# A change to a kernel

A Trainium2 kernel in raw Bass. Each change is traced through the code before it is run; then its result is given, and at the end why.

## The inputs

From the reference program:

~~~python
kernel_name = 'mk_seq_postln_d1_jaxref_r4_f0de2a'
~~~

The reference program's inputs, by name, type and shape:

~~~text
L0_attn_x: float32 [4, 1024, 256]
L0_attn_time_decay: float32 [256]
L0_attn_time_mix_k: float32 [256]
L0_attn_time_mix_v: float32 [256]
L0_attn_time_mix_r: float32 [256]
L0_attn_time_mix_g: float32 [256]
L0_attn_W_r: float32 [256, 256]
L0_attn_W_k: float32 [256, 256]
L0_attn_W_v: float32 [256, 256]
L0_attn_W_g: float32 [256, 256]
L0_attn_W_o: float32 [256, 256]
L0_attn_ln_gamma: float32 [256]
L0_attn_ln_beta: float32 [256]
L0_ffn_w_gate: float32 [704, 256]
L0_ffn_w_up: float32 [704, 256]
L0_ffn_w_down: float32 [256, 704]
~~~

## The kernel

This version passes the check below. Parts that the changes do not touch are left out, as marked.

~~~python
from contextlib import ExitStack
import concourse.bass as bass
from concourse import mybir
F32 = mybir.dt.float32
F32R = mybir.dt.float32r
I32 = mybir.dt.int32
ALU = mybir.AluOpType
ACT = mybir.ActivationFunctionType
AX = mybir.AxisListType
P = 128
B, T, C = 4, 1024, 256
HEADS, D = 16, 16
HID = 704
BLK = 16
KC = C // P
TPB = T // P
MID = P // 2 - 1
NH = (HID + P - 1) // P
HPAD = NH * P
HH = HID // 2
QUADS = HEADS // 4
EPS = 1e-5
TWO_UP = 0x40800000
ROUND_UP = 0x0B400000
ROUND = 1.5 * 2.0 ** 22
BELOW = 1.0 - 2.0 ** -23
R, V, G, K = range(4)
XR = 8
SAFE_DECAY = 1.0
SCAN = 6
FFN = 1
LAG_MAX = 7 + FFN
TAB, LN, LN2, QN = 11, 8, 4, 7
class Tile:
    def __init__(self, b, c, back=0):
        self.b, self.c, self.back = b, c, back
    def count(self, per_tile, more):
        value = self.affine(per_tile * TPB, per_tile * self.c + more)
        return min(value, per_tile * B * TPB) if isinstance(value, int) else value
    def first(self):
        return isinstance(self.b, int) and self.b == 0 and self.c == 0
    def affine(self, per_batch, more):
        return self.b * per_batch + (more + per_batch * self.back)
def wait(eng, sem, value):
    if isinstance(value, int) and value <= 0:
        return
    eng.wait_ge(sem, value)
def tile_at(b, c):
    def tile(lag):
        if isinstance(b, int):
            g = b * TPB + c - lag
            return Tile(g // TPB, g % TPB) if 0 <= g < B * TPB else None
        return Tile(b, (c - lag) % TPB, (c - lag) // TPB)
    return tile
def run_tiles(eng, step, looped, ahead=0, early=None):
    def whole(tile, c=None):
        step(tile)
        if early and c is not None:
            early(c)
# ... lines 60 to 71 left out
def turn_at(stage, general):
    return 0 if general else (2, 3, 4)[stage]
def either_path(eng, flag, run):
    too_fast = eng.value_load(flag[0:1, 0:1], min_val=0, max_val=1)
    with eng.If(too_fast == 0):
        run(False)
    with eng.If(too_fast == 1):
        run(True)
def build(nc, x, time_decay, mix_k, mix_v, mix_r, mix_g, w_r, w_k, w_v, w_g, w_o, gamma, beta,
          w_gate, w_up, w_down, out):
    with ExitStack() as ctx:
        def sb(name, shape, dt=F32):
            return ctx.enter_context(nc.sbuf_tensor(name, shape, dt))[:]
        def sem(name):
            return ctx.enter_context(nc.semaphore(name))
        bank = [ctx.enter_context(nc.psum_tensor(f"bank{i}", [P, 512], F32))[:] for i in range(8)]
        B_T, B_PA, B_PB, B_S0, B_S1, B_O, B_GATE, B_UP = bank
        w_bank = (B_GATE, B_UP)
        s_bank = (B_PA, B_PB, B_S0, B_S1)
        ident = sb("ident", [P, P])
        block = sb("block", [P, P])
# ... lines 93 to 112 left out
        half_decay = sb("half_decay", [P, KC, 2 * D])
        gamma_b = sb("gamma_b", [P, C])
        beta_b = sb("beta_b", [P, C])
        proj_t = sb("proj_t", [P, 5, KC, C])
        late = sb("late", [P, 4 * HID + HH])
        gu_in = late[:, 0:2 * NH * C].rearrange("p (i j c) -> p i j c", i=2, j=NH)
# ... lines 119 to 147 left out
        state = sb("state", [P, 2, KC, 2 * D])
        attn = sb("attn", [P, 2, KC, P])
        u1 = sb("u1", [P, C])
        u = sb("u", [P, C])
        x1 = sb("x1", [P, TPB, C])
# ... lines 153 to 157 left out
        stats = sb("stats", [P, 3, 6])
        mv = sb("mv", [P, 3, 2])
        veps = sb("veps", [P, 3])
        rstd = sb("rstd", [P, 3])
# ... lines 162 to 190 left out
        x_tr, r_v_done, g_k_done, v_tr, s_done = (sem("x_tr"), sem("r_v_done"), sem("g_k_done"),
                                                 sem("v_tr"), sem("s_done"))
        o_done, u_done, wo_done, xq_tr, gu_done = (sem("o_done"), sem("u_done"), sem("wo_done"),
                                                  sem("xq_tr"), sem("gu_done"))
        h_tr, down_done = sem("h_tr"), sem("down_done")
# ... lines 196 to 200 left out
        x_mean, y_mean = sem("x_mean"), sem("y_mean")
        s_moved, sig_ready, xq_t_ready, h_t_ready = (sem("s_moved"), sem("sig_ready"),
                                                    sem("xq_t_ready"), sem("h_t_ready"))
        s_masked, gate_pow_ready, rstd_ready, rstd2_ready = (
            sem("s_masked"), sem("gate_pow_ready"), sem("rstd_ready"), sem("rstd2_ready"))
        xb_ready, state_ready, xq_ready, hq_ready = (sem("xb_ready"), sem("state_ready"),
                                                    sem("xq_ready"), sem("hq_ready"))
        shifted, mixed, kd_ready, attn_ready, s_added, s_half_ready = (
            sem("shifted"), sem("mixed"), sem("kd_ready"), sem("attn_ready"), sem("s_added"),
            sem("s_half_ready"))
        ln_step, xquant_step, hid_step, hquant_step, ln2_step = (
            sem("ln_step"), sem("xquant_step"), sem("hid_step"), sem("hquant_step"), sem("ln2_step"))
        y_ready, xq_copied = sem("y_ready"), sem("xq_copied")
        gu_hi_ready, gu_lo_ready = sem("gu_hi_ready"), sem("gu_lo_ready")
# ... lines 215 to 218 left out
        def heads(ap):
            return bass.AP(tensor=ap.tensor, offset=ap.offset,
                           ap=[list(ap.ap[0]), [4 * D, HEADS // 2], [3 * D, 2], [1, D]])
        def kd_pair(slot, pair):
            a = kd[:, slot, 64 * pair:64 * pair + 64]
            return bass.AP(tensor=a.tensor, offset=a.offset,
                           ap=[list(a.ap[0]), [3 * D, 2], [1, D]])
        def blocks(ap, n):
            return ap.rearrange("p (a k) -> p a k", a=n)
        def per_block(ap, n):
            return ap[:, 0:n].unsqueeze(2).broadcast_to([ap.shape[0], n, BLK])
# ... lines 230 to 237 left out
        def _(sp):
# ... lines 239 to 242 left out
            sp.dma_start(td, time_decay.rearrange("(k p) -> p k", p=P),
                         allow_slow_non_contiguous=True).then_inc(small_in, 16)
            sp.dma_start(gamma_b, gamma.partition_broadcast(P)).then_inc(small_in, 16)
            sp.dma_start(beta_b, beta.partition_broadcast(P)).then_inc(small_in, 16)
            for c in range(2):
# ... lines 248 to 257 left out
            def step(tile):
                t = tile(-2)
                if t is not None:
                    wait(sp, xb_ready, t.count(1, 1 - XR))
                    sp.dma_start(x_tok[:, t.c, :], x_rows[t.count(1, 0)]).then_inc(x_in[t.c], 16)
                t = tile(7 + FFN)
                if t is not None:
                    wait(sp, y_ready, t.count(1, 1))
                    sp.dma_start(out_rows[t.count(1, 0)], y_out[:, t.c % 2, :]
                                 ).then_inc(y_stored[t.c % 2], 16)
# ... lines 268 to 271 left out
        def _(pool):
# ... lines 273 to 290 left out
            def rstd_of(t, i, general):
                wait(pool, ln_step if i < 2 else ln2_step, t.count(LN if i < 2 else LN2,
                                                                  (3, 8, 4)[i]))
                if i:
# ... lines 295 to 297 left out
                if i:
                    ready = x_norm_ready if i == 1 else rstd2_ready
                    wait(pool, (rstd_ready, x_rstd, y_rstd)[i], t.count(1, 1))
                    if general:
                        g.tensor_tensor(nmr[:, i:i + 1], mv[:, i, 0:1], rstd[:, i:i + 1], ALU.mult
                                        ).then_inc((rstd_ready, x_mean, y_mean)[i], 1)
                        wait(pool, (rstd_ready, x_mean, y_mean)[i], t.count(1, 1))
                        g.tensor_tensor(nmr[:, i:i + 1], nmr[:, i:i + 1], minus, ALU.mult
                                        ).then_inc(ready, 1)
                    else:
                        g.tensor_scalar(nmr[:, i:i + 1], mv[:, i, 0:1], rstd[:, i:i + 1], -1.0,
                                        ALU.mult, ALU.mult).then_inc(ready, 1)
            def mask(t, q):
                wait(pool, s_moved, t.count(QUADS, q + 1))
                a = scores[:, t.c % 2, 4 * q:4 * q + 4, :]
                g.affine_select(out=a, in_=a, compare_op=ALU.is_ge, fill=0.0, base=0,
                                pattern=[[0, 4], [1, P]], channel_multiplier=-1
                                ).then_inc(s_masked, 1)
            def scale_x(t, general):
                if t is not None:
                    wait(pool, xquant_step, t.count(QN, QN))
                    wait(pool, xq_tr, t.count(1, 1 - (2 if general else TPB)))
                    nb = C // BLK
                    g.tensor_tensor(blocks(xq[:, t.c], nb), blocks(x_grid, nb),
                                    per_block(x_scale, nb), ALU.mult).then_inc(xq_ready, 1)
            def step(tile, general):
# ... lines 324 to 343 left out
                if t is not None:
                    wait(pool, x_in[t.c], t.affine(16, 16))
                    wait(pool, ln_step, t.count(LN, 5 - 2 * LN))
                    g.tensor_tensor(xb[:, t.c % 2], x_tok[:, t.c], beta_b, ALU.add
                                    ).then_inc(xb_ready, 1)
# ... lines 349 to 368 left out
            def dequantize(n):
                w = pieces[n]
                rows, cols = w.shape
                a = q_grid[0:rows, n % 2, 0:cols]
                pool.wait_ge(q_step[n % 2], QN * (n // 2 + 1))
                nb = cols // BLK
                g.tensor_tensor(blocks(w, nb), blocks(a, nb),
                                per_block(q_scale[0:rows, n % 4], nb), ALU.mult).then_inc(q_ready, 1)
            def pad_hidden():
                pool.wait_ge(q_ready, len(pieces))
                g.memset(hq[:, :, HID:HPAD], 0.0).then_inc(zeroed, 1)
                pool.wait_ge(zeroed, 3)
            def early(c):
                if c == 0:
                    for n in range(len(pieces)):
                        dequantize(n)
                    pad_hidden()
# ... lines 386 to 388 left out
            def run(general):
                if general:
                    g.memset(half_pow, 0.5).then_inc(pow_reset, 1)
                run_tiles(pool, lambda tile: step(tile, general), general,
                          early=early if general else None)
# ... lines 394 to 396 left out
        def _(act):
# ... lines 398 to 404 left out
            def move_x(t):
                wait(act, x_tr, t.count(1, 1))
                wait(act, mixed, t.count(4, -4))
                s.copy(x_t[:, t.c % 2, :, 1:P + 1],
                       B_T[:, 0:C].rearrange("p (k n) -> p k n", k=KC)).then_inc(x_moved, 1)
                wait(act, x_moved, t.count(1, 1))
                prev = x_t[:, t.c % 2, :, 2:3] if t.c == 0 else x_t[:, (t.c + 1) % 2, :, P:P + 1]
                s.copy(x_t[:, t.c % 2, :, 0:1], prev).then_inc(x_t_ready, 1)
# ... lines 413 to 416 left out
            for p in range(4):
                rows = slice(32 * p, 32 * p + 32)
                s.copy(half_decay[rows], B_S0[rows, 0:C].rearrange("p (k n) -> p k n", k=KC)[:, :, rows]
                       ).then_inc(tabs_moved, 1)
            act.wait_ge(zeroed, 2)
            for i in range(5):
                act.wait_ge(w_tr, i + 1)
                s.copy(proj_t[:, i].rearrange("p k c -> p (k c)"), w_bank[i % 2]).then_inc(w_moved, 1)
            def move_gate_up(m):
                n = 5 + 4 * m
                wait(act, gu_lo_ready, KC * m)
                for k in range(KC):
                    for lo, hi in ((0, 512), (512, HID)):
                        act.wait_ge(w_tr, n + 1)
                        cols = slice(m * HID + lo, m * HID + hi)
                        s.copy(gu_hi[:, k, cols], w_bank[n % 2][:, 0:hi - lo]).then_inc(gu_hi_ready, 1)
                        s.copy(gu_full[:, k, lo:hi], w_bank[n % 2][:, 0:hi - lo]
                               ).then_inc(w_moved, 1)
                        n += 1
            def move_down():
                for j in range(NH):
                    act.wait_ge(w_tr, 13 + j + 1)
                    rows = min(P, HID - j * P)
                    s.copy(down_t[0:rows, j], w_bank[(13 + j) % 2][0:rows, 0:C]).then_inc(w_moved, 1)
            def early(c, general):
                for m in range(2):
                    if c == turn_at(m, general):
                        move_gate_up(m)
                if c == turn_at(2, general):
                    move_down()
            def score(t, q):
                wait(act, s_done, t.count(QUADS, q + 1))
                wait(act, o_done, t.count(1, -1))
                src = s_bank[q].rearrange("p (h n) -> p h n", h=4)
                s.copy(scores[:, t.c % 2, 4 * q:4 * q + 4, :], src).then_inc(s_moved, 1)
            def gate(t, i):
                wait(act, gu_done, t.count(2, i + 1))
                wait(act, hid_step, t.count(2, i - 1))
                s.activation(sig_h[:, i], B_GATE[:, 0:HH], ACT.Silu).then_inc(sig_ready, 1)
            def normalised(dst, src, i, sem):
                s.activation(dst, src, ACT.Identity, bias=nmr[:, i:i + 1], scale=rstd[:, i:i + 1]
                             ).then_inc(sem, 1)
            def step(tile, general):
                o_used, u_used = (attn_ready, attn_ready) if general else (o_done, u_done)
                ffn, x_slots = (0, 4) if general else (FFN, TPB)
                t = tile(0)
# ... lines 463 to 471 left out
                if t is not None:
# ... lines 473 to 475 left out
                    if not general:
                        wait(act, s_done, t.count(QUADS, -QUADS))
                        for par in range(2):
                            s.activation(r_par[:, t.c % 2, :, par],
# ... lines 480 to 514 left out
                if t is not None:
                    wait(act, x_norm_ready, t.count(1, 1))
                    wait(act, ln_step, t.count(LN, LN))
                    wait(act, ln2_step, t.count(LN2, 1 - x_slots * LN2))
                    wait(act, xquant_step, t.count(QN, 4 - x_slots * QN))
# ... lines 520 to 528 left out
        def _(pe):
            t_ = nc.tensor
            def transpose_x(t, general):
                wait(pe, x_in[t.c], t.affine(16, 16))
                wait(pe, x_moved, t.count(1, 0))
                wait(pe, v_tok_ready, t.count(1, -1))
                wait(pe, xq_t_ready, t.count(1, -5 - (0 if general else FFN)))
                for k in range(KC):
                    mm = t_.transpose(B_T[:, k * P:(k + 1) * P],
                                      x_tok[:, t.c, k * P:(k + 1) * P], ident)
                mm.then_inc(x_tr, 1)
            pe.wait_ge(const_step, 6)
            transpose_x(Tile(0, 0), False)
            pe.wait_ge(exceeds_ready, 1)
            t_.matmul(B_PB[0:1, 0:KC], ones[:, 0:1], exceeds, start=True, stop=True
                      ).then_inc(exceeds_sum, 1)
            pe.wait_ge(tab_step, 8)
            for k in range(KC):
                mm = t_.transpose(B_O[:, k * P:(k + 1) * P], ipow_t[:, k], ident)
            mm.then_inc(ipow_tr, 1)
            pe.wait_ge(tab_step, TAB)
            for k in range(KC):
                mm = t_.matmul(B_S0[:, k * P:(k + 1) * P], block, diag[:, k],
                               start=True, stop=True)
            mm.then_inc(block_mm, 1)
            pe.wait_ge(w_loaded, 16 * 5)
            def room(n):
                wait(pe, w_moved, n - 1)
            for n in range(5):
                room(n)
                for k in range(KC):
                    for m in range(KC):
                        mm = t_.transpose(w_bank[n % 2][:, k * C + m * P:k * C + (m + 1) * P],
                                          w_in[:, n, m, k * P:(k + 1) * P], ident)
                mm.then_inc(w_tr, 1)
            def turn_gate_up(m):
                pe.wait_ge(q_ready, 3 * (m + 1))
                n = 5 + 4 * m
                for k in range(KC):
                    for lo, hi in ((0, 4), (4, NH)):
                        room(n)
                        for j in range(lo, hi):
                            rows = min(P, HID - j * P)
                            mm = t_.transpose(w_bank[n % 2][:, (j - lo) * P:(j - lo) * P + rows],
                                              gu_in[0:rows, m, j, k * P:(k + 1) * P],
                                              ident[0:rows, 0:rows])
                        mm.then_inc(w_tr, 1)
                        n += 1
            def turn_down():
                pe.wait_ge(q_ready, len(pieces))
                for j in range(NH):
                    n = 13 + j
                    room(n)
                    rows = min(P, HID - j * P)
                    for m in range(KC):
                        mm = t_.transpose(w_bank[n % 2][0:rows, m * P:(m + 1) * P],
                                          down_in[:, m, j * P:j * P + rows], ident)
                    mm.then_inc(w_tr, 1)
            def early(c, general):
                for stage, turn in enumerate((lambda: turn_gate_up(0), lambda: turn_gate_up(1),
                                              turn_down)):
                    if c == turn_at(stage, general):
                        if c >= 4:
                            pe.wait_ge(ln_step, LN * (c - 4) + 4)
                        turn()
                        pe.wait_ge(w_moved, (9, 13, 13 + NH)[stage])
                        if stage == 2:
                            pe.wait_ge(gu_lo_ready, 4)
            pe.wait_ge(w_moved, 5)
            pe.wait_ge(tabs_moved, 5)
            def scores_of(t):
                wait(pe, rv_ready, t.count(1, 2))
                wait(pe, r_par_ready, t.count(2, 4))
                wait(pe, tanh_ready, t.count(1, 2))
                wait(pe, kd_ready, t.count(1, 2))
                wait(pe, ln2_step, t.count(LN2, 1 - (5 + FFN) * LN2))
                wait(pe, h_t_ready, t.count(2, -8 - 2 * FFN))
                wait(pe, s_moved, t.count(QUADS, 0))
                for hf in range(KC):
                    for q in range(QUADS):
                        rows = slice(32 * q, 32 * q + 32)
                        mm = t_.matmul(s_bank[q][:, hf * 256:hf * 256 + 256],
                                       rv[rows, t.c % 4, 1, hf],
                                       r_par[rows, t.c % 2, hf].rearrange("p r n -> p (r n)"),
                                       start=True, stop=True, skip_group_check=True)
                        if hf == KC - 1:
                            mm.then_inc(s_done, 1)
            def sums_of(t):
                wait(pe, kd_ready, t.count(1, 1))
                wait(pe, v_tok_ready, t.count(1, 1))
                wait(pe, attn_ready, t.count(1, 0))
                wait(pe, s_added, t.affine(TPB - 1, t.c))
                for hf in range(KC):
                    for p in range(4):
                        rows = slice(32 * p, 32 * p + 32)
                        mm = t_.matmul(B_O[rows, 256 + 32 * hf:256 + 32 * hf + 32],
                                       v_tok[:, t.c % 4, hf * P + 32 * p:hf * P + 32 * p + 32],
                                       kd_pair(t.c % 4, 4 * hf + p),
                                       start=True, stop=True, skip_group_check=True)
                mm.then_inc(u_done, 1)
                if t.c:
                    wait(pe, state_ready, t.affine(TPB - 1, t.c))
                    for hf in range(KC):
                        for p in range(4):
                            rows = slice(32 * p, 32 * p + 32)
                            t_.matmul(B_O[rows, hf * P:(hf + 1) * P], state[rows, t.c % 2, hf],
                                      rv[rows, t.c % 4, 0, hf], start=(hf == 0), stop=False,
                                      skip_group_check=True)
            def outs_of(t):
                wait(pe, s_masked, t.count(QUADS, QUADS))
                for i in range(4):
                    hf, par = i // 2, i % 2
                    for q in range(QUADS):
                        row = 32 * q
                        h = 8 * hf + 2 * q + par
                        mm = t_.matmul(B_O[row:row + 32, hf * P:(hf + 1) * P],
                                       kd[:, t.c % 4, 32 * h:32 * h + 32], scores[:, t.c % 2, 4 * q + i],
                                       start=(t.c == 0 and i == 0), stop=(par == 1),
                                       skip_group_check=True)
                mm.then_inc(o_done, 1)
            def gate_up(t, i, ffn):
                if i == 0:
                    wait(pe, xq_t_ready, t.count(1, 1))
                    wait(pe, ln_step, t.count(LN, LN * (1 + ffn) + 4))
                wait(pe, sig_ready, t.count(2, i))
                wait(pe, hid_step, t.count(2, i))
                for b, o in ((B_GATE, 0), (B_UP, HID)):
                    parts = [(x, w, k) for x, w in ((xq_hi, gu_hi), (xq_hi, gu_lo), (xq_lo, gu_hi))
                             for k in range(KC)]
                    for n, (x, w, k) in enumerate(parts):
                        mm = t_.matmul(b[:, 0:HH], x[:, t.c % 2, k], w[:, k, o + i * HH:o + (i + 1) * HH],
                                       start=(n == 0), stop=(n == len(parts) - 1))
                mm.then_inc(gu_done, 1)
            def project_g(t):
                for m in range(KC):
                    for k in range(KC):
                        t_.matmul(B_PB[:, m * P:(m + 1) * P], proj_t[:, G, k, m * P:(m + 1) * P],
                                  mix[:, t.c % 2, G, k], start=(k == 0), stop=(k == KC - 1))
            def project_r_v(t, general):
                ffn = 0 if general else FFN
                wait(pe, mixed, t.count(4, 4))
                if not general:
                    wait(pe, h_t_ready, t.count(2, -10 - 2 * ffn))
                    wait(pe, s_moved, t.count(QUADS, 2 - 2 * QUADS))
                    wait(pe, tanh_ready, t.count(1, 0))
                    wait(pe, kd_ready, t.count(1, 0))
                    project_g(t)
                wait(pe, ln2_step, t.count(LN2, 1 - (6 + ffn) * LN2))
                wait(pe, h_t_ready, t.count(2, -10 - 2 * ffn))
                wait(pe, rv_ready, t.count(1, 0))
                if not general:
                    wait(pe, r_par_ready, t.count(2, 0))
                    wait(pe, s_moved, t.count(QUADS, 2 - 2 * QUADS))
                wait(pe, tanh_ready, t.count(1, 0))
                wait(pe, kd_ready, t.count(1, 0))
                for i in (R, V):
                    for m in range(KC):
                        for k in range(KC):
                            o = (i * KC + m) * P
                            mm = t_.matmul(B_PA[:, o:o + P], proj_t[:, i, k, m * P:(m + 1) * P],
                                           mix[:, t.c % 2, i, k], start=(k == 0), stop=(k == KC - 1))
                mm.then_inc(r_v_done, 1)
            def project_g_k(t, general):
                if general:
                    project_g(t)
                    for m in range(KC):
                        for k in range(KC):
                            mm = t_.matmul(B_PB[:, C + m * P:C + (m + 1) * P],
                                           proj_t[:, K, k, m * P:(m + 1) * P],
                                           mix[:, t.c % 2, K, k], start=(k == 0), stop=(k == KC - 1))
                else:
                    for k in range(KC):
                        mm = t_.matmul(B_PB[:, C:2 * C], mix[:, t.c % 2, K, k], proj_t[:, K, k],
                                       start=(k == 0), stop=(k == KC - 1))
                mm.then_inc(g_k_done, 1)
            def spread_heads(t):
                for hf in range(KC):
                    with pe.Fori(0, D) as j:
                        wait(pe, rv_ready, t.count(1, 1))
                        pe.wait_ge(scan_step, t.count(SCAN * KC * D, SCAN * D * hf) + SCAN * j + 2)
                        for b, i in ((B_S0, 1), (B_S1, 0)):
                            mm = t_.matmul(b[:, 0:P], select, rv[:, t.c % 4, i, hf], start=True, stop=True)
                        mm.then_inc(spread, 1)
            def step(tile, general):
                ffn = 0 if general else FFN
                t = tile(4)
                if t is not None and general:
                    spread_heads(t)
                t = tile(0)
                if t is not None and not t.first():
                    transpose_x(t, general)
                t = tile(4)
                if t is not None:
                    wait(pe, attn_ready, t.count(1, 1))
                    wait(pe, sig_ready, t.count(2, -2 - 2 * ffn))
                    wait(pe, ln_step, t.count(LN, 4 - LN))
                    for k in range(KC):
                        mm = t_.matmul(B_GATE[:, 0:C], attn[:, t.c % 2, k], proj_t[:, 4, k],
                                       start=(k == 0), stop=(k == KC - 1))
                    mm.then_inc(wo_done, 1)
                t = tile(5 + ffn)
                if t is not None:
                    wait(pe, xq_ready, t.count(1, 1))
                    wait(pe, v_tok_ready, t.count(1, 4 + ffn))
                    wait(pe, xq_t_ready, t.count(1, 0))
                    wait(pe, x_moved, t.count(1, 6 + ffn))
                    for k in range(KC):
                        mm = t_.transpose(B_T[:, k * P:(k + 1) * P],
                                          xq[:, t.c, k * P:(k + 1) * P], ident)
                    mm.then_inc(xq_tr, 1)
                t = tile(1)
                if t is not None:
                    project_r_v(t, general)
                    project_g_k(t, general)
                t = None if general else tile(3)
                if t is not None:
                    sums_of(t)
                    outs_of(t)
                t = None if general else tile(2)
                if t is not None:
                    scores_of(t)
                t = tile(5 + ffn)
                if t is not None:
                    gate_up(t, 0, ffn)
                t = tile(6 + ffn)
                if t is not None:
                    wait(pe, hq_ready, t.count(1, 1))
                    wait(pe, rv_ready, t.count(1, 6 + ffn))
                    if not general:
                        wait(pe, r_par_ready, t.count(2, 12 + 2 * ffn))
                        wait(pe, s_moved, t.count(QUADS, (4 + ffn) * QUADS + 2))
                    wait(pe, tanh_ready, t.count(1, 6 + ffn))
                    wait(pe, kd_ready, t.count(1, 6 + ffn))
                    wait(pe, ln2_step, t.count(LN2, 1 - LN2))
                    for j in range(NH):
                        b = B_PA if j < 4 else B_PB
                        mm = t_.transpose(b[:, (j % 4) * P:(j % 4 + 1) * P],
                                          hq[:, t.c % 2, j * P:(j + 1) * P], ident)
                    mm.then_inc(h_tr, 1)
                t = tile(1)
                if t is not None:
                    wait(pe, rv_ready, t.count(1, 1))
                    wait(pe, x_moved, t.count(1, 2))
                    wait(pe, xq_t_ready, t.count(1, -3 - ffn))
                    wait(pe, v_tok_ready, t.count(1, 0))
                    for k in range(KC):
                        mm = t_.transpose(B_T[:, k * P:(k + 1) * P], rv[:, t.c % 4, 1, k], ident)
                    mm.then_inc(v_tr, 1)
                t = tile(5 + ffn)
                if t is not None:
                    gate_up(t, 1, ffn)
                t = tile(6 + ffn)
                if t is not None:
                    for j in range(NH):
                        if j in (0, 4):
                            wait(pe, h_t_ready, t.count(2, 1 + j // 4))
                        mm = t_.matmul(B_PA[:, 0:C], hq_t[:, t.c % 2, j], down_t[:, j],
                                       start=(j == 0), stop=(j == NH - 1))
                    mm.then_inc(down_done, 1)
            pe.wait_ge(flag_ready, 2)
            either_path(pe, flag, lambda general: run_tiles(
                pe, lambda tile: step(tile, general), general,
                early=lambda c: early(c, general)))
        @blk.vector
        def _(dve):
            v = nc.vector
            def settle_dve(n):
                v.memset(idle[0:1, 4 + n:5 + n], 0.0)
            def chained(ins, sem, value):
                ins.then_inc(sem, 1)
                wait(dve, sem, value)
            def grid(k, src, dst, nb, scale, inv, mag, sem, at):
                rows = src.shape[0]
                s3, d3, m = blocks(src, nb), blocks(dst, nb), mag[0:rows, 0:nb * BLK]
                sc, iv = scale[0:rows, 0:nb], inv[0:rows, 0:nb]
                if k:
                    wait(dve, sem, at(k))
                if k == 0:
                    ins = v.tensor_reduce(sc, s3, AX.X, ALU.max, apply_absolute_value=True)
                elif k == 1:
                    ins = v.tensor_scalar(sc, sc, 1.0 / 6.0, 1e-12, ALU.mult, ALU.max)
                elif k == 2:
                    ins = v.reciprocal(iv, sc)
                elif k == 3:
                    ins = v.scalar_tensor_tensor(d3, s3, -BELOW, per_block(inv[0:rows], nb),
                                                 ALU.mult, ALU.mult)
                elif k == 4:
                    ins = v.tensor_scalar(m.bitcast(I32), dst.bitcast(I32), TWO_UP, ROUND_UP,
                                          ALU.bitwise_and, ALU.bitwise_or)
                elif k == 5:
                    ins = v.scalar_tensor_tensor(dst, m, ROUND, dst, ALU.max, ALU.add)
                else:
                    ins = v.scalar_tensor_tensor(dst, m, ROUND, dst, ALU.max, ALU.subtract)
                ins.then_inc(sem, 1)
            dve.wait_ge(edecay_done, 1)
            v.tensor_scalar(exceeds, edecay, SAFE_DECAY, None, ALU.is_gt).then_inc(exceeds_ready, 1)
            v.tensor_scalar(edecay_min, edecay, SAFE_DECAY, None, ALU.min).then_inc(exceeds_ready, 1)
            dve.wait_ge(exceeds_sum, 1)
            v.tensor_reduce(idle[0:1, 0:1], B_PB[0:1, 0:KC], AX.X, ALU.max).then_inc(flag_ready, 1)
            dve.wait_ge(flag_ready, 1)
            v.tensor_scalar(flag[0:1], idle[0:1, 0:1], 1.0, None, ALU.min).then_inc(flag_ready, 1)
            dve.wait_ge(const_step, 6)
            first = block.rearrange("p (a b i) -> p b a i", b=2, i=D)[:, :, :, 0]
            v.tensor_reduce(parity, first, AX.X, ALU.add).then_inc(tab_step, 1)
            v.memset(zeros, 0.0).then_inc(tab_step, 1)
            dve.wait_ge(tab_step, 2)
            dve.wait_ge(decay_done, 2)
            n = 2
            for k in range(KC):
                v.tensor_tensor_scan(pow_up[:, k], tab_decay[:, k:k + 1].broadcast_to([P, P // 2]),
# ... lines 839 to 852 left out
            def quantize(n, k):
                w = pieces[n]
                rows, cols = w.shape
                if k == 0:
                    wait(dve, q_ready, n - 3)
                    if n in (0, 3):
                        dve.wait_ge(*((gate_loaded, 16 * 2), (ffn_loaded, 16 * 3))[n // 3])
                if k == 3:
                    wait(dve, q_ready, n - 1)
                grid(k, w, q_grid[0:rows, n % 2, 0:cols], cols // BLK, q_scale[:, n % 4],
                     q_inv[:, n % 4], q_mag[:, n % 2], q_step[n % 2], lambda i: QN * (n // 2) + i)
            def low_parts(m):
                dve.wait_ge(w_moved, 9 + 4 * m)
                for k in range(KC):
                    cols = slice(m * HID, (m + 1) * HID)
                    v.tensor_tensor(gu_lo[:, k, cols], gu_full[:, k],
                                    gu_hi[:, k, cols].bitcast(F32), ALU.subtract
                                    ).then_inc(gu_lo_ready, 1)
            def weights(n):
                for k in range(QN):
                    quantize(n, k)
                    quantize(n + 1, k)
            def early(c, general):
# ... lines 876 to 882 left out
                if c == 0 and general:
                    for n in range(0, len(pieces), 2):
                        weights(n)
                    for m in range(2):
                        low_parts(m)
            def norm(k, src, n, sem, t, first):
                if k:
                    wait(dve, sem, t.count(LN if n < 2 else LN2, first + k - 1))
                if k == 0:
                    v.bn_stats(stats[:, n], src).then_inc(sem, 1)
                elif k == 1:
                    settle_dve(n)
                    v.bn_aggr(mv[:, n], stats[:, n]).then_inc(sem, 1)
                else:
                    v.tensor_scalar(veps[:, n:n + 1], mv[:, n, 1:2], EPS, None, ALU.add
                                    ).then_inc(sem, 1)
            def scan_heads(t):
# ... lines 900 to 902 left out
                for hf in range(KC):
                    done = t.count(SCAN * KC * D, SCAN * D * hf)
                    wait(dve, attn_ready, t.count(1, 0))
                    v.memset(scan_sum[:, hf], 0.0).then_inc(scan_reset, 1)
                    with dve.Fori(0, D) as j:
                        wait(dve, scan_reset, t.count(KC, hf + 1))
                        wait(dve, carry_reset, t.affine(1, 1))
                        wait(dve, kd_ready, t.count(1, 1))
                        carry = scan_carry[:, bass.ds(j + hf * D, 1)]
                        dve.wait_ge(scan_step, done + SCAN * j + 1)
                        v.tensor_scalar(select, block, select_row[:, bass.ds(j, 1)], None, ALU.mult
                                        ).then_inc(scan_step, 1)
                        dve.wait_ge(spread, t.count(KC * D, hf * D) + j + 1)
                        v.tensor_tensor(scan_kv, kd[:, t.c % 4, hf * P:(hf + 1) * P], B_S0[:, 0:P],
                                        ALU.mult).then_inc(scan_step, 1)
                        dve.wait_ge(scan_step, done + SCAN * j + 3)
                        settle_dve(3)
                        v.tensor_tensor_scan(scan_state, decay[:, hf:hf + 1].broadcast_to([P, P]),
                                             scan_kv, carry, ALU.mult, ALU.add
                                             ).then_inc(scan_step, 1)
                        dve.wait_ge(scan_step, done + SCAN * j + 4)
                        v.tensor_tensor(scan_out, scan_state, B_S1[:, 0:P], ALU.mult
                                        ).then_inc(scan_step, 1)
                        v.tensor_copy(carry, scan_state[:, P - 1:P]).then_inc(scan_step, 1)
                        dve.wait_ge(scan_step, done + SCAN * j + 6)
                        v.tensor_tensor(scan_sum[:, hf], scan_sum[:, hf], scan_out, ALU.add
                                        ).then_inc(scan_step, 1)
            def step(tile, general):
                ffn = 0 if general else FFN
                t0, t1, t3, t4 = (tile(lag) for lag in (0, 1, 3, 4))
                t5, t6, t7 = (tile(lag + ffn) for lag in (5, 6, 7))
                tx = t4 if general else tile(5)
                def mix_of(i):
                    if t0 is None:
                        return
                    if i == 0:
                        wait(dve, shifted, t0.count(1, 1))
                        wait(dve, r_v_done, t0.count(1, -1))
                        wait(dve, g_k_done, t0.count(1, -1))
                    for k in range(KC):
                        ins = v.scalar_tensor_tensor(
                            mix[:, t0.c % 2, i, k], shift[:, t0.c % 2, k], mu[:, i, k:k + 1],
                            x_t[:, t0.c % 2, k, 1:P + 1], ALU.mult, ALU.add)
                    ins.then_inc(mixed, 1)
                def xgrid(k):
                    if tx is None:
                        return
                    if k == 0:
                        wait(dve, x1_ready, tx.count(1, 1))
                        wait(dve, xq_ready, tx.count(1, 0))
                    grid(k, x1[:, tx.c], x_grid, C // BLK, x_scale, x_inv, x_mag, xquant_step,
                         lambda i: tx.count(QN, i))
                def hgrid(k):
                    if t6 is None:
                        return
                    if k == 0:
                        wait(dve, hid_step, t6.count(2, 2))
                        wait(dve, hq_ready, t6.count(1, 0))
                    grid(k, hid, h_grid, HID // BLK, h_scale, h_inv, h_mag, hquant_step,
                         lambda i: t6.count(QN, i))
                def norm1(k):
                    if t4 is not None:
                        if k == 0:
                            wait(dve, wo_done, t4.count(1, 1))
                        norm(k, B_GATE[:, 0:C], 0, ln_step, t4, 1)
                def norm2(k):
                    if t4 is not None:
                        if k == 0:
                            wait(dve, ln_step, t4.count(LN, 5))
                        norm(k, u, 1, ln_step, t4, 6)
                def norm3(k):
                    if t7 is not None:
                        if k == 0:
                            wait(dve, ln2_step, t7.count(LN2, 1))
                        norm(k, u2, 2, ln2_step, t7, 2)
                def gated(i):
                    if t5 is None:
                        return
                    if i == 0:
                        wait(dve, hquant_step, t5.count(QN, 0))
                    wait(dve, sig_ready, t5.count(2, i + 1))
                    v.tensor_tensor(hid[:, i * HH:(i + 1) * HH], sig_h[:, i], B_UP[:, 0:HH], ALU.mult
                                    ).then_inc(hid_step, 1)
                if t4 is not None and general:
                    scan_heads(t4)
                    dve.wait_ge(scan_step, t4.count(SCAN * KC * D, SCAN * KC * D) + 1)
                    wait(dve, gate_pow_ready, t4.count(1, 1))
                    wait(dve, wo_done, t4.count(1, -1))
                    v.tensor_tensor(attn[:, t4.c % 2], scan_sum, gate_pow[:, t4.c % 4], ALU.mult
                                    ).then_inc(attn_ready, 1)
                def xstep(k):
                    if not general:
                        xgrid(k)
                def gate_power():
                    if t1 is None:
                        return
                    wait(dve, attn_ready, t1.count(1, -3))
                    wait(dve, tanh_ready, t1.count(1, 1))
                    if general:
                        wait(dve, pow_reset, 1)
                    v.scalar_tensor_tensor(gate_pow[:, t1.c % 4], sig_g[:, t1.c % 2], 1.0, half_pow,
                                           ALU.add, ALU.mult).then_inc(gate_pow_ready, 1)
                hgrid(0)
                hgrid(1)
                if t7 is not None:
                    wait(dve, down_done, t7.count(1, 1))
                    wait(dve, y_ready, t7.count(1, 0))
                    v.tensor_tensor(u2, B_PA[:, 0:C], x1[:, t7.c], ALU.add).then_inc(ln2_step, 1)
                hgrid(2)
                norm3(0)
                norm1(0)
                hgrid(3)
                xstep(0)
                norm1(1)
                norm3(1)
                norm1(2)
                norm3(2)
                if t5 is not None:
                    wait(dve, xq_copied, t5.count(1, 1))
                    wait(dve, gu_done, t5.count(2, -2))
                    v.tensor_tensor(xq_lo[:, t5.c % 2],
                                    B_T[:, 0:C].rearrange("p (k n) -> p k n", k=KC),
                                    xq_hi[:, t5.c % 2].bitcast(F32), ALU.subtract
                                    ).then_inc(xq_t_ready, 1)
                if t4 is not None:
                    v.scalar_tensor_tensor(u1, B_GATE[:, 0:C], mv[:, 0, 0:1], gamma_b,
                                           ALU.subtract, ALU.mult).then_inc(ln_step, 1)
                hgrid(4)
                xstep(1)
                if t4 is not None:
                    wait(dve, ln_step, t4.count(LN, 4))
                    wait(dve, rstd_ready, t4.count(1, 1))
                    wait(dve, xb_ready, t4.count(1, 1))
                    wait(dve, x1_ready, t4.count(1, 0))
                    v.scalar_tensor_tensor(u, u1, rstd[:, 0:1], xb[:, t4.c % 2], ALU.mult, ALU.add
                                           ).then_inc(ln_step, 1)
                if t1 is not None:
                    wait(dve, g_k_done, t1.count(1, 1))
                    wait(dve, tanh_ready, t1.count(1, 1))
                    wait(dve, attn_ready if general else u_done, t1.count(1, -3))
                    if general:
                        v.tensor_copy(kd[:, t1.c % 4, 0:C], B_PB[:, C:2 * C]).then_inc(kd_ready, 1)
                    else:
                        v.tensor_tensor(heads(kd[:, t1.c % 4]),
                                        B_PB[:, C:2 * C].rearrange("p (a b i) -> p a b i", b=2, i=D),
                                        ipow.rearrange("p (a b i) -> p a b i", b=2, i=D), ALU.mult
                                        ).then_inc(kd_ready, 1)
                    if general:
                        gate_power()
                if general:
                    hgrid(5)
                    norm2(0)
                    hgrid(6)
                else:
                    hgrid(5)
                    hgrid(6)
                    norm2(0)
                xstep(2)
                norm2(1)
                moves = t3 is not None and t3.c != TPB - 1 and not general
                if t3 is not None and not general:
                    wait(dve, o_done, t3.count(1, 1))
                    wait(dve, u_done, t3.count(1, 1))
                    wait(dve, gate_pow_ready, t3.count(1, 1))
                    wait(dve, wo_done, t3.count(1, -1))
                    v.tensor_tensor(attn[:, t3.c % 2], B_O[:, 0:256].rearrange("p (k n) -> p k n", k=KC),
                                    gate_pow[:, t3.c % 4], ALU.mult).then_inc(attn_ready, 1)
                norm2(2)
                if moves:
                    part = B_O[:, 256:256 + 4 * D].rearrange("p (k n) -> p k n", k=KC)
                    wait(dve, state_ready, t3.affine(TPB - 1, t3.c))
                    if t3.c == 0:
                        v.tensor_copy(s_part, part).then_inc(s_added, 1)
                    else:
                        v.tensor_tensor(s_part, part, state[:, t3.c % 2], ALU.add
                                        ).then_inc(s_added, 1)
                if not general:
                    gate_power()
                xstep(3)
                gated(0)
                xstep(4)
                mix_of(R)
                if moves:
                    wait(dve, s_added, t3.affine(TPB - 1, t3.c + 1))
                    v.tensor_tensor(s_half, s_part, half_decay, ALU.mult).then_inc(s_half_ready, 1)
# ... lines 1088 to 1103 left out
            def run(general):
                if general:
                    dve.wait_ge(w_tr, 5)
                    v.tensor_reduce(select_row, ident.rearrange("p (h j) -> p j h", j=D), AX.X,
                                    ALU.add).then_inc(select_step, 1)
                    dve.wait_ge(select_step, 1)
                    v.memset(scan_sum, 0.0).then_inc(scan_step, 1)
                run_tiles(dve, lambda tile: step(tile, general), general,
                          early=lambda c: early(c, general))
            dve.wait_ge(flag_ready, 2)
            either_path(dve, flag, run)
_INS = ["L0_attn_x", "L0_attn_time_decay", "L0_attn_time_mix_k", "L0_attn_time_mix_v",
# ... lines 1116 to 1118 left out
_OUTS = [((B, T, C), "float32")]
def kernel(**inputs):
# ... lines 1121 to 1126 left out
    for name in _INS:
        a = _np.ascontiguousarray(inputs[name])
        arrays[f"in_{name}_dram"] = a
        args.append(nc.dram_tensor(f"in_{name}_dram", a.shape, _mybir.dt.from_np(a.dtype), kind="ExternalInput").ap())
    for i, (shape, dtype) in enumerate(_OUTS):
        dt = _mybir.dt.from_np(_np.dtype(dtype))
        args.append(nc.dram_tensor(f"out_{i}_dram", shape, dt, kind="ExternalOutput").ap())
# ... lines 1134 to 1138 left out
~~~

## The check

Each version is built for the chip and then run in the instruction-level simulator with its race detector on. The run must end, and the outputs must be finite and agree with the reference within bounds. A version can fail by a data race, a semaphore race, a deadlock, NaN or inf, wrong values, a read of memory that it has not written, or a refusal by the build. The simulator fills memory that was never written with NaN and refuses most reads of bytes that still belong to an earlier tile.

## Change 1, to the kernel above

~~~diff
--- before.py
+++ after.py
@@ -588,8 +588,6 @@
                 for stage, turn in enumerate((lambda: turn_gate_up(0), lambda: turn_gate_up(1),
                                               turn_down)):
                     if c == turn_at(stage, general):
-                        if c >= 4:
-                            pe.wait_ge(ln_step, LN * (c - 4) + 4)
                         turn()
                         pe.wait_ge(w_moved, (9, 13, 13 + NH)[stage])
                         if stage == 2:
@@ -601,6 +599,7 @@
                 wait(pe, r_par_ready, t.count(2, 4))
                 wait(pe, tanh_ready, t.count(1, 2))
                 wait(pe, kd_ready, t.count(1, 2))
+                wait(pe, ln_step, t.count(LN, 4 - 3 * LN))
                 wait(pe, ln2_step, t.count(LN2, 1 - (5 + FFN) * LN2))
                 wait(pe, h_t_ready, t.count(2, -8 - 2 * FFN))
                 wait(pe, s_moved, t.count(QUADS, 0))
@@ -646,10 +645,9 @@
                                        start=(t.c == 0 and i == 0), stop=(par == 1),
                                        skip_group_check=True)
                 mm.then_inc(o_done, 1)
-            def gate_up(t, i, ffn):
+            def gate_up(t, i):
                 if i == 0:
                     wait(pe, xq_t_ready, t.count(1, 1))
-                    wait(pe, ln_step, t.count(LN, LN * (1 + ffn) + 4))
                 wait(pe, sig_ready, t.count(2, i))
                 wait(pe, hid_step, t.count(2, i))
                 for b, o in ((B_GATE, 0), (B_UP, HID)):
@@ -701,6 +699,16 @@
                         mm = t_.matmul(B_PB[:, C:2 * C], mix[:, t.c % 2, K, k], proj_t[:, K, k],
                                        start=(k == 0), stop=(k == KC - 1))
                 mm.then_inc(g_k_done, 1)
+            def project_out(t, general):
+                if t is not None:
+                    wait(pe, attn_ready, t.count(1, 1))
+                    wait(pe, ln_step, t.count(LN, 4 - LN))
+                    if not general:
+                        wait(pe, s_moved, t.count(QUADS, QUADS + 3))
+                    for k in range(KC):
+                        mm = t_.matmul(B_S0[:, 0:C], attn[:, t.c % 2, k], proj_t[:, 4, k],
+                                       start=(k == 0), stop=(k == KC - 1))
+                    mm.then_inc(wo_done, 1)
             def spread_heads(t):
                 for hf in range(KC):
                     with pe.Fori(0, D) as j:
@@ -717,15 +725,8 @@
                 t = tile(0)
                 if t is not None and not t.first():
                     transpose_x(t, general)
-                t = tile(4)
-                if t is not None:
-                    wait(pe, attn_ready, t.count(1, 1))
-                    wait(pe, sig_ready, t.count(2, -2 - 2 * ffn))
-                    wait(pe, ln_step, t.count(LN, 4 - LN))
-                    for k in range(KC):
-                        mm = t_.matmul(B_GATE[:, 0:C], attn[:, t.c % 2, k], proj_t[:, 4, k],
-                                       start=(k == 0), stop=(k == KC - 1))
-                    mm.then_inc(wo_done, 1)
+                if general:
+                    project_out(tile(4), general)
                 t = tile(5 + ffn)
                 if t is not None:
                     wait(pe, xq_ready, t.count(1, 1))
@@ -749,7 +750,7 @@
                     scores_of(t)
                 t = tile(5 + ffn)
                 if t is not None:
-                    gate_up(t, 0, ffn)
+                    gate_up(t, 0)
                 t = tile(6 + ffn)
                 if t is not None:
                     wait(pe, hq_ready, t.count(1, 1))
@@ -774,9 +775,11 @@
                     for k in range(KC):
                         mm = t_.transpose(B_T[:, k * P:(k + 1) * P], rv[:, t.c % 4, 1, k], ident)
                     mm.then_inc(v_tr, 1)
+                if not general:
+                    project_out(tile(3), general)
                 t = tile(5 + ffn)
                 if t is not None:
-                    gate_up(t, 1, ffn)
+                    gate_up(t, 1)
                 t = tile(6 + ffn)
                 if t is not None:
                     for j in range(NH):
@@ -964,7 +967,7 @@
                     if t4 is not None:
                         if k == 0:
                             wait(dve, wo_done, t4.count(1, 1))
-                        norm(k, B_GATE[:, 0:C], 0, ln_step, t4, 1)
+                        norm(k, B_S0[:, 0:C], 0, ln_step, t4, 1)
                 def norm2(k):
                     if t4 is not None:
                         if k == 0:
@@ -1025,7 +1028,7 @@
                                     xq_hi[:, t5.c % 2].bitcast(F32), ALU.subtract
                                     ).then_inc(xq_t_ready, 1)
                 if t4 is not None:
-                    v.scalar_tensor_tensor(u1, B_GATE[:, 0:C], mv[:, 0, 0:1], gamma_b,
+                    v.scalar_tensor_tensor(u1, B_S0[:, 0:C], mv[:, 0, 0:1], gamma_b,
                                            ALU.subtract, ALU.mult).then_inc(ln_step, 1)
                 hgrid(4)
                 xstep(1)
~~~

### Trace

1. Hunks in order.
- `early`: removes the `ln_step` wait before a turn with `c >= 4` (banks B_GATE/B_UP).
- `scores_of`: adds `wait(pe, ln_step, t.count(LN, 4 - 3 * LN))`.
- `gate_up`: loses `ffn` and its `ln_step` wait.
- New `project_out`: the attn × `proj_t[:, 4]` product goes to `B_S0[:, 0:C]`, with waits on `attn_ready`, `ln_step` and, in the fast path, `s_moved`.
- PE `step`: the old block writing B_GATE for tile(4), with its `sig_ready` wait, goes. The general path calls `project_out(tile(4))` at the same place; the fast path calls `project_out(tile(3))` after the v transposes.
- Two call sites of `gate_up` lose an argument.
- DVE `norm1` and `u1` read B_S0 in place of B_GATE.

2. Removed waits on B_GATE. They kept gate products and weight turns off the projection result that DVE was still reading. After the change no projection lands in B_GATE, and its remaining users are the w_bank turns, `gate_up` and the Silu read. `gate_up` still waits `sig_ready` and `hid_step`; `early` still waits `w_moved` through `room`. Both `gate_up` calls match the new signature. This closes.

3. Who else uses B_S0? `s_bank = (B_PA, B_PB, B_S0, B_S1)`, so scores with q = 2 write all 512 columns of it; the prologue's block product uses it too. `pe.wait_ge(tabs_moved, 5)` precedes the tile loop, so the prologue reads are over. The projection operands have the shapes they had before, 256 fp32 columns in one bank, `start` on k = 0 only, so the accumulate flags are sound provided the bank is free.

4. Does `project_out` overwrite scores not yet copied? At step g it takes tile g-3, and scores of tile g-2 were issued just before. The wait is `4*(g-3)+4+3 = 4*(g-2)+3`, the third copy (q = 2) of tile g-2. At g = 3 it is 7: tile 1's q = 2. At g = 20 it is 75 = 4*18+3. At g = 34 it is min(131, 128) = 128, all copies. The copy out of B_S0 is finished each time.

5. Does `project_out` overwrite an earlier projection that DVE still reads? It waits `ln_step` 8*(g-3)-4 = 8*(g-4)+4. For each tile the increments are norm1 1 to 3, u1 4, u 5, norm2 6 to 8. So that value means u1 of tile g-4 has finished. Closed.

6. Can the new position hang? It needs `attn_ready` g-2, from DVE step g. DVE reaches that attn after `o_done` and `u_done` of tile g-3, both issued earlier in PE step g, and before `gated(0)`, so it does not need `gate_up(…, 1)`. The ACT order of `score(t, 2)` against `gate(t, 1)` lies in left-out lines; the printed text cannot settle that half.

7. General path. `spread_heads` writes B_S0, DVE multiplies from it, and attn comes after the scan; `project_out` waits `attn_ready`. The next tile's spread waits `scan_step` values incremented in the next DVE step. In the previous step DVE waited `ln_step` 8t+4 before u, so u1 had been seen complete. Closed.

8. Does the next `scores_of` overwrite the projection before DVE has read it? Scores at step g are for s = g-2. The projection made at step g-1 is tile g-4 = s-2, and DVE reads it in step g, twice: `norm1(0)` and `u1`. Release needs `ln_step` 8(s-2)+4 = 8s-12. The line written gives 8s+4-24 = 8s-20 = 8(s-3)+4, the u1 of tile s-3, one tile too early.

9. Does another wait cover it? `wait(pe, kd_ready, t.count(1, 2))` asks for s+2 = g, the kd of tile g-1, produced in DVE step g. There kd comes after `wait(dve, ln_step, t4.count(LN, 4))` with t4 = g-4. So for g = 20: s = 18, `kd_ready` 20 implies `ln_step` 8*16+4 = 132, exactly the needed value, although the new line asks only 124. For ordinary steps the hazard is closed by `kd_ready`, correcting the first impression of step 8.

10. Last scores: g = 33, s = 31. Now `kd_ready` is min(33, 32) = 32, reached by tile 31's kd in DVE step 32. In that step t4 is 28. So it implies u1 of tile 28, while B_S0 holds the projection of tile 29 from PE step 32, read in DVE step 33. The new wait is 8*28+4 = 228; u1 of tile 29 gives 236. `rv_ready`, `r_par_ready` and `tanh_ready` are capped at 32, 64, 32 likewise. `s_moved` is 124, tile 30's copies. `h_t_ready` is 2*31-10 = 52, tile 25. `ln2_step` is 4*31+1-24 = 101, the u2 of tile 25: in DVE step 33 (t7 = 25), but before `hgrid(2)`, `norm3(0)`, `norm1(0)` and u1.

11. Earlier PE waits in step 33: transpose_x and tile(1) work are absent. The xq transpose needs `xq_ready` 28, whose quantization began as tx = 27 in DVE step 32. `sums_of(30)` needs `attn_ready` 30 (DVE step 32), `s_added` 7*3+6 = 27 and `state_ready` 27, both for tile 29's state, whose `s_added` and `s_half` come from DVE step 32. `outs_of(30)` needs `s_masked` 124, made from tile 30's copies. The Pool step around `mask` is left out, so a chance wait of Pool on tile 29's u1 cannot be wholly excluded. It could not sit behind tile 29's `ln_step` count of 8, since `norm2(2)` follows the attn that needs `o_done` 31. The first rstd asks only count 3, which precedes u1.

12. So on the printed waits, once u2 of tile 25 completes PE may write scores of tile 31 into B_S0, while DVE still has `norm1(0)` and u1 of tile 29 to read from that bank. The Trainium skill's PSUM page says that TensorE writing and VectorE reading one bank and quadrant at once is a collision the hardware does not arbitrate, and that the guard must be a semaphore. The old guard in `gate_up` (8*27+16+4 = 236 at this step) is gone and came for a different bank.

13. Weighing: the fault at g = 33 is an unordered write against a read, independent of timing for a detector; the overwritten projection would also spoil tile 29's values. The ACT order and the Pool order remain unseen and rank lower. The forecast is a data race on B_S0 in the tail of the fast path.

Verdict before the run: it fails with a data race (chance of passing: 14 in 100).

### Result

The version failed with a data race.

~~~text
PsumBankConflict: PSUM bank conflict (core 0): PE WRITE(bank3) and the earlier DVE READ(bank3) both use PSUM bank 3, partitions 0-31, and nothing orders them: the earlier instruction is DVE instruction #1386 and engine PE is only synchronized with DVE instructions through #1383.
Prior Instruction I-14235 : DVE BNStats wait:S[wo_done]>=30 out=[dt.float32@stats_set:[[18, 128], [1, 6]]] in=[dt.float32@bank3_set:[[512, 128], [1, 256]]]  update:S[ln_step]++1
Current Instruction I-8782 :  PE Matmult out=[dt.float32@bank3_set:[[512, 128], [1, 256]]] in=[dt.float32@r_par_set+66048:[[1024, 32], [1, 256]], dt.float32@rv_set+132864:[[2048, 32], [1, 128]]] start_tensor_calc=True stop_tensor_calc=True tile_size=(32, 128) tile_position=(64, 0) 
~~~

## Trying a fix

Steps 8 and 10 found it: `4 - 3 * LN` names the wrong tile's u1. The DVE read with `wo_done` >= 30 is tile 29's `norm1(0)` from bank3, `B_S0`. The PE write at tile_position (64, 0) is `scores_of` with q = 2. The repair must require u1 of tile s-2.

~~~diff
--- before.py
+++ after.py
@@ -600,5 +600,5 @@
                 wait(pe, tanh_ready, t.count(1, 2))
                 wait(pe, kd_ready, t.count(1, 2))
-                wait(pe, ln_step, t.count(LN, 4 - 3 * LN))
+                wait(pe, ln_step, t.count(LN, 4 - 2 * LN))
                 wait(pe, ln2_step, t.count(LN2, 1 - (5 + FFN) * LN2))
                 wait(pe, h_t_ready, t.count(2, -8 - 2 * FFN))
~~~

For s = 31 the wait becomes 8*31-12 = 236, u1 of tile 29, so both DVE reads precede the scores. In ordinary steps `kd_ready` already required that event, so no new order arises there. In step 33 u1 needs the xq transpose issued earlier and `gate_up` products of the previous step, not these scores. A hang through left-out ACT or Pool order is the remaining risk, and looks small. Chance of passing: 91 in 100.

The patched version passed the check.

The passing run confirms that the count for u1 of tile s-2 removes the conflict, and that the new wait does not hang in the simulator; the patched version was not run on a chip. It is a cure: both DVE reads of `B_S0` now come before the scores. It adds order only at s = 31, where an unsafe overlap is given up, and keeps the whole move to `B_S0`. The printed lines show no other place to mend.

## Why change 1 failed

The deciding rule is that two engines using one PSUM bank and quadrant must be ordered; the Trainium skill's PSUM page gives it as a semaphore guard, and the message says that nothing orders the two. Before the change the projection went to `B_GATE`, where the `ln_step` wait in `gate_up` held off the next writer until the `u1` instruction had read that bank. By that page an overlap on a chip raises `PSUM_COLLISION` and gives wrong data; this was not run there.

The trace in hindsight. Step 10 decided it, and the run bears out its position for the last covering wait. Step 11 left a possible Pool order open because lines are left out; the message settles that no such order reached PE for this read. Step 6 rested on left-out ACT lines; the patched version, with the same placement and a stricter wait, ended its run, so no hang came from it in the simulator. The trace named no second fault.

To carry over. When a result moves into a PSUM bank that another stage reuses, compute the release count for the last reader, and test it in the pipeline's drain steps, where capped waits on other semaphores can stop covering an off-by-one-tile count.
